# A change to a kernel

A Trainium2 kernel in raw Bass. Each change is traced through the code before it is run; then its result is given, and at the end why.

## The inputs

From the reference program:

~~~python
kernel_name = 'mk_perceiver_d2_seqx_r4_526a19'
~~~

The reference program's inputs, by name, type and shape:

~~~text
x: float32 [16, 64, 256]
ctx_1024: float32 [16, 256, 256]
fside_BxSxS2_0: float32 [16, 64, 256]
mask_BxSxS2_ik1: int32 [16, 64, 256]
L0_xattn_wq_k: float32 [256, 256]
L0_xattn_wq_b: float32 [256]
L0_xattn_wk_k: float32 [256, 256]
L0_xattn_wk_b: float32 [256]
L0_xattn_wv_k: float32 [256, 256]
L0_xattn_wv_b: float32 [256]
L0_xattn_wo_k: float32 [256, 256]
L0_xattn_wo_b: float32 [256]
L0_attn_Wq: float32 [256, 256]
L0_attn_bq: float32 [256]
L0_attn_Wk: float32 [256, 256]
L0_attn_bk: float32 [256]
L0_attn_Wv: float32 [256, 256]
L0_attn_bv: float32 [256]
L0_attn_Wr: float32 [256, 512]
L0_attn_br: float32 [512]
L0_attn_Wo: float32 [256, 256]
L0_attn_bo: float32 [256]
L0_ffn_gate_w: float32 [8, 256]
L0_ffn_gate_b: float32 [8]
L0_ffn_expert_w: float32 [8, 256, 256]
L0_ffn_expert_b: float32 [8, 256]
L1_xattn_W_q: float32 [256, 256]
L1_xattn_b_q: float32 [256]
L1_xattn_W_k: float32 [256, 256]
L1_xattn_b_k: float32 [256]
L1_xattn_W_v: float32 [256, 256]
L1_xattn_b_v: float32 [256]
L1_xattn_W_o: float32 [256, 256]
L1_xattn_b_o: float32 [256]
L1_attn_a_params: float32 [128]
L1_attn_B_w: float32 [256, 256]
L1_attn_C_w: float32 [256, 256]
L1_attn_D: float32 [256]
L1_ffn_norm1_w: float32 [256]
L1_ffn_Wq: float32 [256, 256]
L1_ffn_Wk: float32 [256, 64]
L1_ffn_Wv: float32 [256, 64]
L1_ffn_Wo: float32 [256, 256]
L1_ffn_norm2_w: float32 [256]
L1_ffn_router_w: float32 [256, 8]
L1_ffn_router_b: float32 [8]
L1_ffn_W1: float32 [8, 256, 1024]
L1_ffn_b1: float32 [8, 1024]
L1_ffn_W2: float32 [8, 256, 1024]
L1_ffn_b2: float32 [8, 1024]
L1_ffn_W3: float32 [8, 1024, 256]
L1_ffn_b3: float32 [8, 256]
~~~

## The kernel

This version passes the check below. Parts that the changes do not touch are left out, as marked.

~~~python
from contextlib import ExitStack
import numpy as np
import concourse.bass as bass
from concourse import mybir
F32 = mybir.dt.float32
F16 = mybir.dt.float16
I32 = mybir.dt.int32
U32 = mybir.dt.uint32
ALU = mybir.AluOpType
ACT = mybir.ActivationFunctionType
AX = mybir.AxisListType
P = 128
SEQS, SEQ, D = 16, 64, 256
KEYS = 256
TOKENS = SEQS * SEQ
TILES = TOKENS // P
DC = D // P
HEADS, DH = 16, 16
PAIRS = HEADS // 2
ROT = 32
EXPERTS = 8
FF = 1024
# ... lines 23 to 25 left out
PIECE = 512
PIECES = DC * 2 * FF // PIECE + FT * D // PIECE
# ... lines 28 to 41 stand in the diff
    "ffn": {"gate_w": 16, "gate_b": 8, "we": 4096, "be": 16},
    "xa1": {"wq": 512, "wk": 512, "wv": 512, "wo": 512, "bq": 2, "bk": 2, "bv": D, "bo": D},
# ... lines 44 to 50 stand in the diff
    def __init__(self, sem, base):
        self.sem, self.base = sem, base
def hold(eng, signal, n):
    if isinstance(n, int) and n <= 0:
        return
    eng.wait_ge(signal.sem, n + (signal.base + CREDIT))
# ... lines 57 to 71 left out
        self.eng, self.sem, self.n = eng, sem, 0
    def link(self, ins):
        ins.then_inc(self.sem, 1)
        self.n += 1
        self.eng.wait_ge(self.sem, self.n)
    def mark(self, ins):
        ins.then_inc(self.sem, 1)
        self.n += 1
    def join(self):
        self.eng.wait_ge(self.sem, self.n)
    def restart(self):
        if self.n:
            self.join()
            self.eng.sem_clear(self.sem)
            self.n = 0
def build(nc, t):
    ctx = ExitStack()
    with ctx:
        def sb(name, cols, dt=F32):
            return ctx.enter_context(nc.sbuf_tensor(name, [P, cols], dt))
        def sem(name):
            return ctx.enter_context(nc.semaphore(name))
        W = {}
        arena = sb("arena", RING * PIECES * PIECE)
        taken = 0
        for pack, fields in PACKS.items():
# ... lines 98 to 110 left out
        ident = W["const"]["ident"]
# ... lines 112 to 115 left out
        xn = sb("xn", D)
# ... lines 117 to 121 left out
        half = sb("half", 3)
        junk = sb("junk", D)
        probs = sb("probs", 2 * PAIRS * KEYS)
        pt = sb("pt", 2 * PAIRS * 2 * P)
        ctx_t = sb("ctx_t", 2 * DC * KEYS)
# ... lines 127 to 130 left out
        kbuf = sb("kbuf", 4 * 1024, F16)
        vbuf = sb("vbuf", 4 * 512, F16)
        qbuf = sb("qbuf", 4 * 2048, F16)
# ... lines 134 to 139 left out
        k32, q32 = kbuf[:, :].bitcast(F32), qbuf[:, :].bitcast(F32)[:, 0:512]
        v32, pt32 = vbuf[:, :].bitcast(F32), pt
        spare = qbuf[:, :].bitcast(F32)
# ... lines 143 to 156 left out
        xs = sb("xs", 2 * DC * P)
# ... lines 158 to 166 left out
        blocks, keys, turns = q32, k32[:, 0:256], k32[:, 512:1024]
# ... lines 168 to 172 left out
        hot = sb("hot", TILES * EXPERTS)
        hot2 = sb("hot2", TILES * EXPERTS)
# ... lines 175 to 177 left out
        ones = sb("ones", P)
        half_ident = sb("half_ident", P, F16)
        two = sb("two", 1)
        wb = sb("wb", DC * D)
        cg = sb("cg", DC * D)
# ... lines 183 to 190 left out
        rot2 = sb("rot2", 2 * D)
        vsum = rot
        comb = sb("comb", TILES * EXPERTS)
        combT = gateT
        wgt = sb("wgt", TILES * 4)
        ring = [arena[:, i * PIECES * PIECE:(i + 1) * PIECES * PIECE].bitcast(F16).rearrange("p (j n) -> p j n", j=PIECES)
                for i in range(RING)]
# ... lines 198 to 216 stand in the diff
        AB = ps[:, 2048:3072]
# ... lines 218 to 224 stand in the diff
            out = {}
# ... lines 226 to 242 left out
        G = {
            "ln": signals(rows_turned),
            "xa0": signals({**cross_counts, "weighted": 2 * SEQS, **each(8 * SEQS, "masked powered"), "negated": SEQS}),
            "sa": signals({**inner_counts, **each(TILES, "r_projected r_taken biased")}),
            "ffn": signals({**rows_turned, **each(TILES, "projected resid"), "expert": 16 * CHUNKS,
                            "relued": 16 * CHUNKS, "added": 14 * CHUNKS}),
# ... lines 249 to 269 left out
        routed, placed, ranked, scattered = sem("routed"), sem("placed"), sem("ranked"), sem("scattered")
        weights_in = [sem(f"weights_in{s}") for s in range(RING)]
        weights_ready, biases_in = sem("weights_ready"), sem("biases_in")
        rows_in = [sem(f"rows_in{s}") for s in range(AHEAD)]
        rows_turned_, x_taken, hidden_done, silued, gated_done = (
# ... lines 275 to 290 stand in the diff
        def value_slot(st, i):
            return tile(v32, i % 4) if st == "la" else v32[:, (i % 2) * 512:(i % 2) * 512 + D]
# ... lines 293 to 296 left out
        XA1_PIECES = 2 * INNER_STEPS + 2 * (TILES + 1)
# ... lines 298 to 304 stand in the diff
                sp.sem_inc(counter, CREDIT)
# ... lines 306 to 308 left out
            for name in ("const", "xa0"):
                sp.dma_start(W[name]["whole"], t[name]).then_inc(loaded[name][0], 16)
            def load_context(st, b):
                hold(sp, G[st]["c_split"], b - 1)
                sp.sem_inc(sp_passed, 1)
                src = t["ctx"][bass.ds(b, 1), :, :].rearrange("b p n -> (b p) n")
                sp.dma_start(contexts[b % 2], src).then_inc(ctx_loaded[b % 2], 16)
            def load_gp_turned(b):
                hold(sp, G["xa0"]["pt_dve"], 2 * b - 2)
                sp.sem_inc(sp_passed, 1)
                src = t["gp_turned"][bass.ds(b, 1), :, :].rearrange("b p n -> (b p) n")
# ... lines 320 to 345 left out
            for name in ("xa1", "la", "moe"):
                sp.dma_start(W[name]["whole"], t[name]).then_inc(loaded[name][0], 16)
# ... lines 348 to 359 left out
            for b in range(2):
# ... lines 361 to 367 stand in the diff
                pass_piece(c)
            for k in range(XA1_STEPS):
                if k == 0:
                    load_context("xa1", 2)
                if k + 3 < SEQS:
# ... lines 373 to 378 stand in the diff
                sp.dma_start(ring[e % RING], w_parts[e * PIECES:(e + 1) * PIECES, :, :].rearrange("j p n -> p j n"))\
                  .then_inc(weights_in[e % RING], 16)
            for s in range(2):
                sp.wait_ge(piece_stored[s], 16 * EXPERTS * PIECES // 2)
# ... lines 383 to 393 stand in the diff
                hold(sp, G["blocks"]["summed"], before)
                sp.sem_inc(sp_passed, 1)
# ... lines 396 to 405 stand in the diff
            def turn_rows(g, h):
# ... lines 407 to 426 left out
                last.then_inc(g["projected"].sem, 1)
# ... lines 428 to 555 left out
                    last.then_inc(g["projected"].sem, 1)
# ... lines 557 to 685 left out
                    last.then_inc(g["projected"].sem, 1)
# ... lines 687 to 791 left out
                    last.then_inc(g["projected"].sem, 1)
# ... lines 793 to 833 left out
                    last.then_inc(g["summed"].sem, 1)
# ... lines 835 to 845 left out
                    last.then_inc(g["projected"].sem, 1)
# ... lines 847 to 863 left out
                        turn_rope(k - 4)
# ... lines 865 to 889 stand in the diff
                if b >= 1:
                    pe.wait_ge(x_taken, b)
# ... lines 892 to 897 stand in the diff
                at = pe.value_load(place_of[0:1, b:b + 1], min_val=0, max_val=(RING - 1) * 2 * PIECES * PIECE)
                return e, weight_cols[:, bass.ds(at, 2 * PIECES * PIECE)]
            def hidden(b, e, weights):
                pe.wait_ge(chosen_, b + 1)
                if b >= 1:
                    pe.wait_ge(silued, 2 * b)
# ... lines 904 to 910 stand in the diff
                for j in range(4):
                    bank = S[:, j * 512:(j + 1) * 512]
                    for k in range(DC):
                        hi, lo = (block_x[:, b % 2, (2 * part + k) * P:(2 * part + k + 1) * P] for part in range(2))
                        o = (k * 4 + j) * 2 * PIECE
                        w_hi, w_lo = weights[:, o:o + PIECE], weights[:, o + PIECE:o + 2 * PIECE]
# ... lines 917 to 919 left out
                    if j % 2 == 1:
                        last.then_inc(hidden_done, 1)
            def turn_hidden(b):
                for hf in range(2):
                    pe.wait_ge(gated_done, 2 * b + hf + 1)
# ... lines 925 to 955 stand in the diff
                    down(b - 2, held[b - 2][1])
        @block.scalar
        def _(act):
# ... lines 959 to 963 left out
            def copy_turned(g, h):
                hold(act, g["turned"], h + 1)
                act.activation(XT[:, :, bass.ts(h, P)], C[:, 0:256].rearrange("p (c n) -> p c n", c=DC), ACT.Copy)\
                   .then_inc(g["xt"].sem, 1)
# ... lines 968 to 1040 left out
            def inner(st, scale):
# ... lines 1042 to 1059 left out
                def copy_rows(i):
                    hold(act, g["turned"], i + 1)
# ... lines 1062 to 1068 stand in the diff
                    hold(act, g["rstd"], i)
# ... lines 1070 to 1140 left out
            if "la" in RUN:
                inner("la", LA_SCALE)
            act.wait_ge(routed, 1)
            act.activation(wgt[:, 8:16], wgt[:, 0:8], ACT.Exp).then_inc(prep_act, 1)
            def load_rows(b):
                act.dma_start(block_rows[:, b % AHEAD, :], x_rows[b * BLOCK:(b + 1) * BLOCK, :])\
                   .then_inc(rows_in[b % AHEAD], 16)
            def take_rows(b):
# ... lines 1149 to 1171 stand in the diff
                    for hf in range(2):
                        if b >= 1:
# ... lines 1174 to 1179 stand in the diff
                        if b >= 3:
                            hold(act, G["blocks"]["summed"], b - 2)
                        r = slice(hf * 512, (hf + 1) * 512)
                        act.activation(hid[:, (b - 1) % 2, 0, r], AB[:, r], ACT.Copy).then_inc(hid_hi, 1)
# ... lines 1184 to 1186 left out
        def _(pool):
            chain = Chain(pool, pool_chain)
            for i, value in enumerate((-0.5, LN_EPS, RMS_EPS)):
                pool.memset(half[:, i:i + 1], value).then_inc(made, 1)
            pool.memset(ones[:, :], 1.0).then_inc(made, 1)
            pool.wait_ge(made, 4)
# ... lines 1193 to 1198 stand in the diff
                pool.tensor_tensor(out, temp, half[:, 0:1], ALU.pow).then_inc(g[signal].sem, 1)
# ... lines 1200 to 1242 left out
                    pool.tensor_tensor(lo, contexts[b % 2], hi, ALU.subtract).then_inc(g["c_split"].sem, 1)
# ... lines 1244 to 1294 left out
            def inner(st):
                g, w, prev = G[st], W[st], G[PREV[st]]
                pool.wait_ge(*loaded[st])
                for k in range(INNER_STEPS):
# ... lines 1299 to 1301 left out
                    if live(k, 3, TILES):
                        if st == "sa":
                            root_of_variance(g, k - 3)
                        else:
                            inverse_root(g, k - 3, 2, mv[:, 0:1], "squared", "rstd", rstd2[:, (k - 3) % 2:(k - 3) % 2 + 1])
                            pool.tensor_tensor(tile(x, k - 3), tile(x, k - 3), tile(xn_all, k - 3), ALU.add)\
                                .then_inc(g["summed_up"].sem, 1)
# ... lines 1309 to 1315 stand in the diff
                    else:
# ... lines 1317 to 1323 left out
            if "sa" in RUN:
                inner("sa")
                pool.wait_ge(*loaded["xa1"])
# ... lines 1327 to 1416 left out
            pool.wait_ge(cleared, 16)
            pool.wait_ge(routed, 3)
# ... lines 1419 to 1432 stand in the diff
            K = W["const"]
# ... lines 1434 to 1442 left out
            def add_output(g, h, src):
# ... lines 1444 to 1446 left out
                dve.tensor_tensor(tile(x, h), src, tile(x, h), ALU.add).then_inc(g["resid"].sem, 1)
# ... lines 1448 to 1641 left out
                        chain.mark(dve.tensor_scalar(part, both[b][:, :, 0, :], K["par_x"][:, 0:1], None, ALU.mult))
# ... lines 1643 to 1694 left out
            def by_tile(v):
                return v.rearrange("p (t e) -> p t e", e=8)
            def tiles_of(row):
                return row.unsqueeze(1).broadcast_to([P, TILES, 8])
# ... lines 1699 to 1718 left out
                    chain.mark(dve.tensor_tensor(by_tile(dst[:, :]), tiles_of(K["iota"][:, 0:8]),
                                                 by_tile(topf[:, :])[:, :, rank:rank + 1].broadcast_to([P, TILES, 8]),
                                                 ALU.is_equal))
# ... lines 1722 to 1728 left out
                dve.tensor_tensor(bec[:, :].rearrange("p (e f) -> p e f", e=8), w["be"].rearrange("p (e f) -> p e f", e=8),
                                  counts[:, :].unsqueeze(2).broadcast_to([P, 8, 2]), ALU.mult).then_inc(prep_dve, 1)
# ... lines 1731 to 1743 left out
                    dve.tensor_tensor(total, total, relu[:, a % 4, :], ALU.add).then_inc(g["added"].sem, 1)
# ... lines 1745 to 1770 left out
            if "ssm" in RUN:
# ... lines 1772 to 1789 left out
                for k in range(TILES + 3):
                    if live(k, 3, TILES):
                        i = k - 3
                        hold(dve, g["rstd"], i + 1)
                        dve.tensor_scalar(tile(xn_all, i), tile(x, i), mv_pair[:, 2 * (i % 4):2 * (i % 4) + 1],
                                          rstd_pair[:, i % 4:i % 4 + 1], ALU.subtract, ALU.mult).then_inc(g["normed"].sem, 1)
# ... lines 1796 to 1806 left out
                    if live(k, 2, TILES):
                        i = k - 2
                        add_output(g, i, S[:, 1024 + (i % 2) * 512:1024 + (i % 2) * 512 + D])
# ... lines 1810 to 1815 stand in the diff
            dve.wait_ge(*loaded["moe"])
            dve.wait_ge(prep_mm, 6)
            chain.link(dve.tensor_tensor(by_tile(logit[:, :]), by_tile(S[:, 768:832]), tiles_of(w["router_b"]), ALU.add))
# ... lines 1819 to 1827 left out
            tops, found = by_tile(top[:, :]), by_tile(topf[:, :])
            for rank, dst in ((0, hot), (1, hot2)):
# ... lines 1830 to 1836 stand in the diff
            dve.wait_ge(ranked, 1)
            above, blocks_of, ends, starts = route[:, 128:192], route[:, 72:80], route[:, 80:88], route[:, 88:96]
            chain.link(dve.tensor_tensor(by_tile(above), S[:, 1024:1032].unsqueeze(2).broadcast_to([P, 8, 8]),
                                         tiles_of(K["steps"]), ALU.is_gt))
# ... lines 1841 to 1849 stand in the diff
            chain.link(dve.tensor_scalar(owners, owners, float(EXPERTS - 1), None, ALU.min))
# ... lines 1851 to 1853 left out
            chain.link(dve.tensor_scalar(sixth, owners, float(2 * RING), -RING * slot_cols, ALU.is_ge, ALU.mult))
# ... lines 1855 to 1904 stand in the diff
                        dve.wait_ge(silued, 2 * b + hf + 1)
# ... lines 1906 to 1914 stand in the diff
                        if b >= 3:
# ... lines 1916 to 1939 stand in the diff
    p = np.arange(P)
    c = {"ident": np.eye(P)}
    par = (p[:, None] // DH) % 2 == np.arange(2)[None, :]
    c["par_x"] = par
# ... lines 1944 to 1950 stand in the diff
    c["halves"] = (p % 32)[:, None] // EXPERTS == np.arange(2)[None, :]
# ... lines 1952 to 1954 left out
    half = D // 2
# ... lines 1956 to 1973 left out
def pack(name, parts):
    fields = PACKS[name]
    return np.ascontiguousarray(np.concatenate(
        [np.asarray(parts[f]).reshape(P, fields[f]).astype(np.float32, copy=False) for f in fields], axis=1))
def lay_out(v):
# ... lines 1979 to 1996 left out
    by_tile = lambda r: r.reshape(-1, 2, 4, 2, ROT).transpose(0, 1, 3, 2, 4).reshape(-1, 4 * P)
# ... lines 1998 to 2010 left out
    wk = f["Wk"].reshape(D, 4, DH)[:, groups].reshape(D, D)
# ... lines 2012 to 2024 stand in the diff
        .reshape(EXPERTS * PIECES, P, PIECE)
    return {n: np.ascontiguousarray(a) for n, a in out.items()}
def program(nc, arrays):
# ... lines 2028 to 2037 stand in the diff
    from concourse.bass_utils import run_bass_kernel_spmd as run
    nc = bacc.Bacc("TRN2", target_bir_lowering=False, num_devices=1)
# ... lines 2040 to 2044 stand in the diff
~~~

## The check

Each version is built for the chip and then run in the instruction-level simulator with its race detector on. The run must end, and the outputs must be finite and agree with the reference within bounds. A version can fail by a data race, a semaphore race, a deadlock, NaN or inf, wrong values, a read of memory that it has not written, or a refusal by the build. The simulator fills memory that was never written with NaN and refuses most reads of bytes that still belong to an earlier tile. The race detector takes semaphore waits and drains, with what follows from them, as order. Queue order serves between TensorE's matmuls and transposes, except in the row-tile case below; on another engine it does not order a compute instruction's write after an earlier compute instruction's read, whatever the distance. It also counts as data races, when nothing orders them, two engines on one PSUM bank and 32-partition quadrant, reads included; two matmuls from different row tiles of one tiling mode into one bank and quadrant; and two Pool instructions in which different Q7 cores both read or both write the same 16 partitions, the cores being counted from each operand's start partition. A wait on an engine's compute instruction covers its earlier compute instructions. Most reads of SBUF or PSUM bytes last written under another tensor's name are refused, padding included.

## Change 1, to the kernel above

~~~diff
--- before.py
+++ after.py
@@ -28,14 +28,16 @@
 BLOCK = 128
 BLOCKS = (2 * TOKENS + EXPERTS * (BLOCK - 1)) // BLOCK
 RING = 3
-AHEAD = 8
+AHEAD = 7
+FAST = 3
+ROW = 2 * D + 8
 LN_EPS, RMS_EPS = 1e-5, 1e-6
 CREDIT = 1
 BIG = 3.0e38
 INNER_STEPS = TILES + 4
 SA_SCALE, LA_SCALE = (DH + ROT) ** -0.5, DH ** -0.5
 PACKS = {
-    "const": {"ident": P, "par_x": 2, "par_s": 2, "par_o": 32, "iota": 24, "causal": SEQ, "tri": P, "cos": P, "sin": P,
+    "const": {"ident": P, "par_x": 2, "par_s": 2, "par_o": 32, "iota": P, "ids": TILES, "junk": 1, "causal": SEQ, "tri": P, "cos": P, "sin": P,
               "before": P, "steps": 8, "lane": 1, "halves": 2},
     "xa0": {"wq": 512, "wk": 512, "wv": 512, "wo": 512, "bq": 2, "bk": 2, "bv": D, "bo": D},
     "sa": {"wq": 512, "wk": 512, "wr": 1024, "wv": 512, "wo": 512, "bq": 4, "bk": 2, "br": 4, "bv": D, "bo": D},
@@ -44,7 +46,7 @@
     "ssm": {"bw": 512, "ct": 512, "a": 1, "d": DC},
     "four": {"fwd": 512, "inv": 512, "sines": P},
     "la": {"wq": 512, "wk": 512, "wv": 512, "wo": 512, "norm1": D, "norm2": D},
-    "moe": {"router_w": 16, "router_b": 8, "b3": D},
+    "moe": {"router_w": 16, "router_b": 8},
 }
 STAGED = ("xa0", "sa", "ffn", "xa1", "ssm", "four", "la")
 class Signal:
@@ -198,19 +200,28 @@
         weight_cols = arena[:, :].bitcast(F16)
         piece_in = sb("piece_in", 2 * PIECE)
         piece_out = sb("piece_out", 4 * PIECE, F16)
-        row_parts = [probs[:, o:o + 1024].bitcast(F16) for o in (1024, 3072)]
+        half_before, half_ones = sb("half_before", P, F16), sb("half_ones", P, F16)
+        row_regions = [probs[:, 1024:1804], probs[:, 3072:3852], pt[:, 3072:3852]]
+        def row_part(i):
+            at = i // 3 * (ROW // 2)
+            return row_regions[i % 3][:, at:at + ROW // 2].bitcast(F16)
         slots, owner = neg[:, 64:64 + 2 * TILES].bitcast(U32), neg[:, 0:24].bitcast(I32)
         place_of, ends_of = neg[:, 24:48].bitcast(I32), neg[:, 48:56].bitcast(I32)
-        block_rows = qbuf[:, 4096:4096 + AHEAD * 2 * D].rearrange("p (s n) -> p s n", s=AHEAD)
+        block_rows = qbuf[:, 4096:4096 + AHEAD * ROW].rearrange("p (s n) -> p s n", s=AHEAD)
+        row_tags = spare[:, 2048:2048 + AHEAD * ROW // 2].rearrange("p (s n) -> p s n", s=AHEAD)[:, :, D:D + 4]
         block_x = qbuf[:, 2048:2048 + 2 * 512].rearrange("p (s n) -> p s n", s=2)
         gated = ctx_t
-        hidden_rows = probs[:, 0:2 * FF].rearrange("p (s n) -> p s n", s=2)
+        hidden_rows = [probs[:, o:o + FF] for o in (0, 2048)]
+        one_hot = [b[:, :].bitcast(F16).rearrange("p (t n) -> p t n", n=BLOCK) for b in (xs, rot2, wb)]
         hid = pt[:, :].bitcast(F16)[:, 0:4 * FF].rearrange("p (s a n) -> p s a n", s=2, a=2)
-        choice = vbuf[:, 1024:1024 + 2 * BLOCK].rearrange("p (s n) -> p s n", s=2)
-        bias_rows, bias_rest, biases = qbuf[:, 0:512], probs[:, 2048:2560], probs[:, 2560:3072]
+        choice = vbuf[:, 1024:1024 + 4 * BLOCK].rearrange("p (s n) -> p s n", s=4)
+        bias_rows, bias_rest, biases = cg[:, :].bitcast(F16)[:, 0:768], probs[:, 2048:2816], ctx_t[:, 0:768]
         block_out = vbuf[:, :].bitcast(F32)[:, 0:2 * D].rearrange("p (s n) -> p s n", s=2)
-        fetched = pt[:, :].rearrange("p (s n) -> p s n", n=D)
         route = kbuf[:, :].bitcast(F32)[:, 64:704]
+        tags = k32[:, 736:768].rearrange("p (t n) -> p t n", n=4)
+        row_weight, is_first, is_empty = k32[:, 768:772], k32[:, 772:773], k32[:, 773:774]
+        row_of = k32[:, 776:780].bitcast(U32)
+        near = [k32[:, 784 + i * 8:792 + i * 8] for i in range(5)]
         owners = route[:, 96:120]
         ps = ctx.enter_context(nc.psum_tensor("ps", [P, 8 * 512], F32))
         S = ps[:, 0:2048]
@@ -218,7 +229,7 @@
         M = ps[:, 3072:3584]
         C = ps[:, 3584:4096]
         sums = [ps[:, o:o + D] for o in (3072, 3584)]
-        turned_rows = M[:, 0:256].bitcast(F16)
+        turned_rows, gathered = M[:, 0:256].bitcast(F16), M
         block_sums = C[:, 0:D]
         shared = {}
         def signals(counts):
@@ -275,16 +286,14 @@
             sem(n) for n in ("block_turned", "block_x", "block_hidden", "block_silu", "block_gated"))
         biases_split, chosen_, h_turned, hid_hi, hid_lo, out_taken = (
             sem(n) for n in ("biases_split", "block_chosen", "block_h_turned", "block_hid_hi", "block_hid_lo", "block_taken"))
-        out_stored = [sem(f"out_stored{s}") for s in range(2)]
-        fetch_done = [sem(f"fetch_done{s}") for s in range(TILES)]
-        finished, cleared = sem("finished"), sem("cleared")
+        x_stored, prepared, added, hot_ready = (sem(n) for n in ("x_stored", "row_prepared", "rows_added", "hot_ready"))
+        cleared = sem("cleared")
         dve_chain, pool_chain = sem("dve_chain"), sem("pool_chain")
         dve_passed, pool_passed, act_passed, sp_passed = (sem(e + "_passed") for e in ("dve", "pool", "act", "sp"))
         made = sem("made")
         prep_mm, prep_dve, prep_act = sem("prep_mm"), sem("prep_dve"), sem("prep_act")
         tables, logits_taken = sem("tables"), sem("logits_taken")
         turn_tables, d_spread = sem("turn_tables"), sem("d_spread")
-        stored = sem("stored")
         block = ctx.enter_context(nc.Block())
         def tile(ap, h):
             return ap[:, bass.ts(h, D)]
@@ -298,7 +307,7 @@
         XA1_STEPS = SEQS + 1
         LA_PIECES = XA1_PIECES + 2 * XA1_STEPS
         LA_EXTRA = EXPERTS * PIECES - LA_PIECES - INNER_STEPS
-        w_parts, x_rows, y_rows = t["w_parts"], t["x_rows"], t["y_rows"]
+        w_parts, x_rows = t["w_parts"], t["x_rows"]
         @block.sync
         def _(sp):
             for counter, _ in shared.values():
@@ -361,7 +370,7 @@
                 load_context("xa1", b)
             sp.wait_ge(made, 6)
             sp.dma_start(x_rows.rearrange("(b p) n -> p b n", p=BLOCK),
-                         piece_out[:, 0:2 * D].unsqueeze(1).broadcast_to([BLOCK, BLOCKS, 2 * D])).then_inc(cleared, 16)
+                         piece_out[:, 0:ROW].unsqueeze(1).broadcast_to([BLOCK, BLOCKS, ROW])).then_inc(cleared, 16)
             load_piece(0)
             load_piece(1)
             for c in range(XA1_PIECES):
@@ -373,6 +382,8 @@
                     load_context("xa1", k + 3)
                 pass_piece(XA1_PIECES + 2 * k)
                 pass_piece(XA1_PIECES + 2 * k + 1)
+            hold(sp, G["xa1"]["c_split"], SEQS)
+            sp.dma_start(biases, t["b12"]).then_inc(biases_in, 16)
             for c in range(LA_PIECES, EXPERTS * PIECES):
                 pass_piece(c)
             def load_expert(e):
@@ -383,11 +394,17 @@
             load_expert(0)
             load_expert(1)
             hold(sp, G["la"]["xt"], TILES)
-            sp.dma_start(biases, t["b12"]).then_inc(biases_in, 16)
             load_expert(2)
+            hold(sp, G["la"]["summed_up"], TILES)
+            sp.dma_start(t["out"][0:TOKENS, :].rearrange("(i p) n -> p i n", p=P),
+                         x[:, :].rearrange("p (i n) -> p i n", n=D)).then_inc(x_stored, 16)
+            sp.dma_start(t["out"][TOKENS:TOKENS + P, :], x[:, 0:D]).then_inc(x_stored, 16)
             for e in range(RING):
                 sp.wait_ge(weights_in[e], 16)
                 sp.sem_inc(weights_ready, 1)
+            sp.wait_ge(scattered, 16 * 2 * TILES)
+            for b in range(AHEAD):
+                sp.dma_start(block_rows[:, b, :], x_rows[b * BLOCK:(b + 1) * BLOCK, :]).then_inc(rows_in[b], 16)
             sp.wait_ge(routed, 2)
             for e in range(RING, EXPERTS):
                 before = sp.value_load(ends_of[0:1, e - RING:e - RING + 1], min_val=0, max_val=BLOCKS)
@@ -396,10 +413,7 @@
                 load_expert(e)
                 sp.wait_ge(weights_in[e % RING], 16 * (e // RING + 1))
                 sp.sem_inc(weights_ready, 1)
-            for i in range(TILES):
-                sp.wait_ge(finished, i + 1)
-                sp.dma_start(t["out"][:, i * D:(i + 1) * D], x[:, i * D:(i + 1) * D]).then_inc(stored, 16)
-            sp.wait_ge(stored, 16 * TILES)
+            sp.wait_ge(added, 16 * BLOCKS)
         @block.tensor
         def _(pe):
             pe.wait_ge(*loaded["const"])
@@ -865,25 +879,15 @@
             if "la" in RUN:
                 inner("la")
             w = W["moe"]
+            pe.wait_ge(made, 8)
             pe.wait_ge(prep_dve, 6)
-            chosen = route[:, 0:64]
-            pe.matmul(S[:, 512:576], W["const"]["before"], chosen, start=True, stop=False)
+            chosen = kbuf[:, 128:192]
+            pe.matmul(S[:, 512:576], half_before[:, :], chosen, start=True, stop=False)
             for i in range(TILES - 1):
                 later = chosen[:, i * 8:(i + 1) * 8].unsqueeze(1).broadcast_to([P, TILES - 1 - i, 8])
-                pe.matmul(S[:, 512 + (i + 1) * 8:576].rearrange("p (t e) -> p t e", e=8), ones[:, :], later,
+                pe.matmul(S[:, 512 + (i + 1) * 8:576].rearrange("p (t e) -> p t e", e=8), half_ones[:, :], later,
                           start=False, stop=i == TILES - 2)
-            pe.matmul(S[:, 1024:1032], ones[:, :], route[:, 64:72], start=True, stop=True).then_inc(ranked, 1)
-            pe.wait_ge(prep_dve, 7)
-            for i in range(TILES):
-                last = pe.transpose(AB[0:8, i * P:(i + 1) * P], comb[:, i * 8:(i + 1) * 8], ident)
-            last.then_inc(prep_mm, 1)
-            pe.wait_ge(prep_dve, 8)
-            for i in range(TILES):
-                if i >= 2:
-                    pe.wait_ge(prep_dve, 8 + i - 1)
-                pe.matmul(sums[i % 2], combT[0:8, i * P:(i + 1) * P], w["b3"][0:8, :],
-                          start=True, stop=True).then_inc(prep_mm, 1)
-            pe.wait_ge(prep_dve, 8 + TILES)
+            pe.matmul(S[:, 1024:1032], half_ones[:, :], kbuf[:, 192:200], start=True, stop=True).then_inc(ranked, 1)
             ident16 = half_ident[:, :]
             def turn_block(b):
                 pe.wait_ge(rows_in[b % AHEAD], 16 * (b // AHEAD + 1))
@@ -892,6 +896,15 @@
                 for q in range(4):
                     last = pe.transpose(turned_rows[:, q * P:(q + 1) * P],
                                         block_rows[:, b % AHEAD, q * P:(q + 1) * P], ident16)
+                last.then_inc(rows_turned_, 1)
+            def gather(b):
+                pe.wait_ge(hot_ready, b + 1)
+                if b >= 1:
+                    pe.wait_ge(x_taken, b)
+                for q in range(4):
+                    for i in range(TILES):
+                        last = pe.matmul(gathered[:, q * P:(q + 1) * P], row_part(i)[:, q * P:(q + 1) * P],
+                                         one_hot[b][:, i, :], start=i == 0, stop=i == TILES - 1)
                 last.then_inc(rows_turned_, 1)
             def find_weights(b):
                 e = pe.value_load(owner[0:1, b:b + 1], min_val=0, max_val=EXPERTS - 1)
@@ -904,7 +917,7 @@
                     pe.wait_ge(gated_done, 2 * b)
                 for j in range(4):
                     r = slice(32 * j, 32 * j + 32)
-                    pe.matmul(S[:, j * 512:(j + 1) * 512], choice[r, b % 2, :], bias_rows[r, :],
+                    pe.matmul(S[:, j * 512:(j + 1) * 512], choice[r, b % 4, :], bias_rows[r, 0:512],
                               start=True, stop=False, skip_group_check=True)
                 pe.wait_ge(x_taken, b + 1)
                 pe.wait_ge(weights_ready, e + 1)
@@ -925,31 +938,36 @@
                     if b >= 1:
                         pe.wait_ge(hid_lo, 2 * b - 1 + hf)
                     for f in range(4 * hf, 4 * hf + 4):
-                        last = pe.transpose(AB[:, f * P:(f + 1) * P], hidden_rows[:, b % 2, f * P:(f + 1) * P], ident)
+                        last = pe.transpose(AB[:, f * P:(f + 1) * P], hidden_rows[b % 2][:, f * P:(f + 1) * P], ident)
                     last.then_inc(h_turned, 1)
             def down(b, weights):
                 pe.wait_ge(hid_lo, 2 * b + 2)
                 if b >= 1:
                     pe.wait_ge(out_taken, b)
+                pe.matmul(block_sums, choice[0:32, b % 4, :], bias_rows[0:32, 512:768], start=True, stop=False)
                 for f in range(FT):
                     hi, lo = (hid[:, b % 2, part, f * P:(f + 1) * P] for part in range(2))
                     o = (8 + f // 2) * 2 * PIECE + (f % 2) * D
                     w_hi, w_lo = weights[:, o:o + D], weights[:, o + PIECE:o + PIECE + D]
-                    pe.matmul(block_sums, hi, w_hi, start=f == 0, stop=False)
+                    pe.matmul(block_sums, hi, w_hi, start=False, stop=False)
                     pe.matmul(block_sums, lo, w_hi, start=False, stop=False)
                     last = pe.matmul(block_sums, hi, w_lo, start=False, stop=f == FT - 1)
                 last.then_inc(G["blocks"]["summed"].sem, 1)
-            pe.wait_ge(made, 5)
+            hold(pe, G["la"]["row_lo"], TILES)
+            gather(0)
             pe.wait_ge(routed, 2)
             pe.wait_ge(biases_split, 1)
-            turn_block(0)
             held = {}
             for b in range(BLOCKS + 2):
-                if b + 1 < BLOCKS:
+                if FAST < b + 1 < BLOCKS:
                     turn_block(b + 1)
                 if b < BLOCKS:
                     held[b] = find_weights(b)
                     hidden(b, *held[b])
+                if b + 1 < FAST:
+                    gather(b + 1)
+                if b + 1 == FAST:
+                    turn_block(b + 1)
                 if 1 <= b <= BLOCKS:
                     turn_hidden(b - 1)
                 if b >= 2:
@@ -1062,7 +1080,7 @@
                     act.activation(XT[:, :, i * P:(i + 1) * P], C[:, 256:512].rearrange("p (c n) -> p c n", c=DC),
                                    ACT.Copy).then_inc(g["xt"].sem, 1)
                 def take_high(i):
-                    act.activation(row_parts[i % 2][:, (i // 2) * 2 * D:(i // 2) * 2 * D + D], xn[:, :], ACT.Copy)\
+                    act.activation(row_part(i)[:, 0:D], xn[:, :], ACT.Copy)\
                        .then_inc(g["row_hi"].sem, 1)
                 def square(i):
                     hold(act, g["resid"], i + 1)
@@ -1149,23 +1167,19 @@
                 act.wait_ge(rows_turned_, b + 1)
                 if b >= 2:
                     act.wait_ge(hidden_done, 2 * b - 2)
-                act.activation(block_x[:, b % 2, :], turned_rows, ACT.Copy).then_inc(x_taken, 1)
+                act.activation(block_x[:, b % 2, :], gathered if b < FAST else turned_rows, ACT.Copy).then_inc(x_taken, 1)
+            def take_sums(b):
+                hold(act, G["blocks"]["summed"], b + 1)
+                act.wait_ge(prepared, 2 * b + 2)
+                if b >= 2:
+                    act.wait_ge(added, 16 * (b - 1))
+                act.activation(block_out[:, b % 2, :], block_sums, ACT.Copy, scale=row_weight[:, b % 4:b % 4 + 1])\
+                   .then_inc(out_taken, 1)
                 if b + AHEAD < BLOCKS:
                     load_rows(b + AHEAD)
-            def take_sums(b):
-                hold(act, G["blocks"]["summed"], b + 1)
-                if b >= 2:
-                    act.wait_ge(out_stored[b % 2], 16 * (b // 2))
-                act.activation(block_out[:, b % 2, :], block_sums, ACT.Copy).then_inc(out_taken, 1)
-                act.wait_ge(out_taken, b + 1)
-                act.dma_start(y_rows[b * BLOCK:(b + 1) * BLOCK, :], block_out[:, b % 2, :])\
-                   .then_inc(out_stored[b % 2], 16)
-            act.wait_ge(scattered, 16 * 2 * TILES)
-            for b in range(AHEAD):
-                load_rows(b)
             take_rows(0)
             for b in range(BLOCKS + 2):
-                if b + 1 < BLOCKS:
+                if FAST < b + 1 < BLOCKS:
                     take_rows(b + 1)
                 if b < BLOCKS:
                     act.wait_ge(hidden_done, 2 * b + 1)
@@ -1174,6 +1188,8 @@
                             act.wait_ge(gated_done, 2 * b - 1 + hf)
                         r = slice(hf * 512, (hf + 1) * 512)
                         act.activation(gated[:, r], S[:, r], ACT.Silu).then_inc(silued, 1)
+                if b + 1 <= FAST:
+                    take_rows(b + 1)
                 if 1 <= b <= BLOCKS:
                     for hf in range(2):
                         act.wait_ge(h_turned, 2 * b - 1 + hf)
@@ -1193,6 +1209,8 @@
             pool.wait_ge(*loaded["const"])
             pool.tensor_copy(half_ident[:, :], ident).then_inc(made, 1)
             pool.memset(piece_out[:, 0:2 * PIECE], 0.0).then_inc(made, 1)
+            pool.tensor_copy(half_before[:, :], W["const"]["before"]).then_inc(made, 1)
+            pool.tensor_copy(half_ones[:, :], ones[:, :]).then_inc(made, 1)
             def inverse_root(g, h, eps, source, waited, signal, out=rstd[:, :], temp=var[:, :]):
                 hold(pool, g[waited], h + 1)
                 chain.link(pool.tensor_tensor(temp, source, half[:, eps:eps + 1], ALU.add))
@@ -1309,7 +1327,7 @@
                     if live(k, 4, TILES) and st == "la":
                         i = k - 4
                         hold(pool, g["row_hi"], i + 1)
-                        own = row_parts[i % 2][:, (i // 2) * 2 * D:(i // 2 + 1) * 2 * D]
+                        own = row_part(i)[:, 0:2 * D]
                         pool.tensor_tensor(own[:, D:], xn[:, :], own[:, 0:D], ALU.subtract).then_inc(g["row_lo"].sem, 1)
                     if st == "sa":
                         pieces = range(2 * k, 2 * k + 2)
@@ -1419,14 +1437,14 @@
             for i in range(TILES):
                 for rank in range(2):
                     pool.indirect_dma_start(x_rows[:, :], bass.IndirectOffsetOnAxis(ap=slots[:, 2 * i + rank:2 * i + rank + 1], axis=0),
-                                            row_parts[i % 2][:, i // 2 * 2 * D:(i // 2 + 1) * 2 * D], None).then_inc(scattered, 16)
-            for s in range(2):
-                pool.wait_ge(out_stored[s], 16 * ((BLOCKS + 1 - s) // 2))
-            for i in range(TILES):
-                for rank in range(2):
-                    pool.indirect_dma_start(fetched[:, 2 * i + rank, :], None, y_rows[:, :],
-                                            bass.IndirectOffsetOnAxis(ap=slots[:, 2 * i + rank:2 * i + rank + 1], axis=0))\
-                        .then_inc(fetch_done[i], 16)
+                                            row_part(i), None).then_inc(scattered, 16)
+            pool.wait_ge(x_stored, 32)
+            for b in range(BLOCKS):
+                pool.wait_ge(out_taken, b + 1)
+                if b >= 1:
+                    pool.wait_ge(added, 16 * b)
+                pool.indirect_dma_start(t["out"][:, :], bass.IndirectOffsetOnAxis(ap=row_of[:, b % 4:b % 4 + 1], axis=0),
+                                        block_out[:, b % 2, :], None, compute_op=ALU.add).then_inc(added, 16)
         @block.vector
         def _(dve):
             chain = Chain(dve, dve_chain)
@@ -1810,6 +1828,14 @@
                         chain.link(dve.bn_stats(stat6[:, :], tile(x, i)))
                         dve.bn_aggr(mv_pair[:, 2 * (i % 4):2 * (i % 4) + 2], stat6[:, :]).then_inc(g["stats"].sem, 1)
                     chain.restart()
+            hold(dve, G["ssm"]["projected"], TILES)
+            dve.wait_ge(biases_in, 16)
+            chain.link(dve.tensor_copy(bias_rows, biases))
+            chain.link(dve.tensor_tensor(bias_rest, biases, bias_rows, ALU.subtract))
+            chain.link(dve.tensor_scalar(bias_rest, bias_rest, K["halves"][:, 1:2], None, ALU.mult))
+            dve.scalar_tensor_tensor(out=bias_rows, in0=bias_rows, scalar=K["halves"][:, 0:1], in1=bias_rest,
+                                     op0=ALU.mult, op1=ALU.add).then_inc(biases_split, 1)
+            dve.wait_ge(biases_split, 1)
             if "la" in RUN:
                 inner("la", LA_SCALE)
             w = W["moe"]
@@ -1830,7 +1856,7 @@
                 chain.mark(dve.tensor_tensor(by_tile(dst[:, :]), tiles_of(K["iota"][:, 0:8]),
                                              found[:, :, rank:rank + 1].broadcast_to([P, TILES, 8]), ALU.is_equal))
             chain.join()
-            chosen, per_tile = route[:, 0:64], route[:, 64:72]
+            chosen, per_tile = kbuf[:, 128:192], kbuf[:, 192:200]
             chain.link(dve.tensor_tensor(chosen, hot[:, :], hot2[:, :], ALU.add))
             dve.tensor_reduce(per_tile, chosen.rearrange("p (t e) -> p e t", e=8), AX.X, ALU.add).then_inc(prep_dve, 1)
             dve.tensor_tensor(wgt[:, 0:8], tops[:, :, 1], tops[:, :, 0], ALU.subtract).then_inc(routed, 1)
@@ -1841,9 +1867,33 @@
             chain.link(dve.tensor_reduce(blocks_of, by_tile(above), AX.X, ALU.add))
             chain.link(dve.tensor_tensor_scan(ends, ones[:, 0:8], blocks_of, 0.0, ALU.mult, ALU.add))
             chain.mark(dve.tensor_tensor(starts, ends, blocks_of, ALU.subtract))
+            place = route[:, 384:448]
+            chain.join()
+            chain.link(dve.scalar_tensor_tensor(out=by_tile(place), in0=tiles_of(starts), scalar=float(BLOCK),
+                                                in1=by_tile(S[:, 512:576]), op0=ALU.mult, op1=ALU.add))
+            spots = route[:, 576:592].rearrange("p (t r) -> p t r", r=2)
+            for rank, src in ((0, hot), (1, hot2)):
+                picked = route[:, 448 + rank * 64:512 + rank * 64]
+                chain.link(dve.tensor_tensor(picked, place, src[:, :], ALU.mult))
+                chain.mark(dve.tensor_reduce(spots[:, :, rank], by_tile(picked), AX.X, ALU.add))
+            chain.join()
+            def spread_spots(b):
+                apart, first_at, second_at, mine, at = near
+                chain.mark(dve.tensor_scalar(first_at, spots[:, :, 0], float(-BLOCK * b), None, ALU.add))
+                chain.mark(dve.tensor_scalar(second_at, spots[:, :, 1], float(-BLOCK * b), None, ALU.add))
+                chain.link(dve.tensor_tensor(apart, spots[:, :, 0], spots[:, :, 1], ALU.subtract))
+                chain.link(dve.scalar_tensor_tensor(out=mine, in0=first_at, scalar=float(BLOCK), in1=apart,
+                                                    op0=ALU.is_lt, op1=ALU.mult))
+                if b >= 1:
+                    chain.link(dve.scalar_tensor_tensor(out=mine, in0=first_at, scalar=0.0, in1=mine,
+                                                        op0=ALU.is_ge, op1=ALU.mult))
+                chain.link(dve.tensor_tensor(at, mine, second_at, ALU.add))
+                dve.tensor_tensor(one_hot[b], K["iota"].unsqueeze(1).broadcast_to([P, TILES, BLOCK]),
+                                  at.unsqueeze(2).broadcast_to([P, TILES, BLOCK]), ALU.is_equal).then_inc(hot_ready, 1)
+            spread_spots(0)
             past = route[:, 192:384]
             chain.link(dve.tensor_tensor(by_tile(past), ends.unsqueeze(1).broadcast_to([P, 24, 8]),
-                                         K["iota"].unsqueeze(2).broadcast_to([P, 24, 8]), ALU.is_le))
+                                         K["iota"][:, 0:24].unsqueeze(2).broadcast_to([P, 24, 8]), ALU.is_le))
             chain.link(dve.tensor_reduce(route[:, 96:120], by_tile(past), AX.X, ALU.add))
             third, sixth = route[:, 592:616], route[:, 616:640]
             slot_cols = float(2 * PIECES * PIECE)
@@ -1855,50 +1905,45 @@
             chain.link(dve.tensor_tensor(third, third, sixth, ALU.add))
             dve.scalar_tensor_tensor(out=place_of[:, :], in0=owners, scalar=slot_cols, in1=third,
                                      op0=ALU.mult, op1=ALU.add).then_inc(routed, 1)
-            dve.wait_ge(routed, 2)
-            place = route[:, 384:448]
-            chain.link(dve.scalar_tensor_tensor(out=by_tile(place), in0=tiles_of(starts), scalar=float(BLOCK),
-                                                in1=by_tile(S[:, 512:576]), op0=ALU.mult, op1=ALU.add))
-            spots = route[:, 576:592].rearrange("p (t r) -> p t r", r=2)
-            for rank, src in ((0, hot), (1, hot2)):
-                picked = route[:, 448 + rank * 64:512 + rank * 64]
-                chain.link(dve.tensor_tensor(picked, place, src[:, :], ALU.mult))
-                chain.mark(dve.tensor_reduce(spots[:, :, rank], by_tile(picked), AX.X, ALU.add))
+            def choose_biases(b):
+                if b >= 4:
+                    hold(dve, G["blocks"]["summed"], b - 3)
+                dve.tensor_scalar(choice[:, b % 4, :], owners[:, b:b + 1].broadcast_to([P, P]), K["lane"], None,
+                                  ALU.is_equal).then_inc(chosen_, 1)
+            choose_biases(0)
+            dve.wait_ge(prep_act, 2)
+            chain.mark(dve.tensor_copy(tags[:, :, 0], K["ids"]))
+            chain.mark(dve.tensor_copy(tags[:, :, 1], found[:, :, 0]))
+            chain.link(dve.tensor_scalar(wgt[:, 16:24], wgt[:, 8:16], 1.0, None, ALU.add))
+            chain.link(dve.reciprocal(wgt[:, 24:32], wgt[:, 16:24]))
+            chain.link(dve.tensor_tensor(tags[:, :, 3], wgt[:, 8:16], wgt[:, 24:32], ALU.mult))
+            chain.link(dve.tensor_tensor(tags[:, :, 2], wgt[:, 24:32], tags[:, :, 3], ALU.subtract))
+            for r, region in enumerate(row_regions):
+                own = (TILES + 2 - r) // 3
+                chain.mark(dve.tensor_copy(region.rearrange("p (t n) -> p t n", n=ROW // 2)[:, 0:own, D:D + 4],
+                                           tags[:, r::3, :]))
             chain.join()
             dve.tensor_copy(slots[:, :], route[:, 576:592]).then_inc(routed, 1)
-            dve.wait_ge(prep_act, 2)
-            chain.link(dve.tensor_scalar(wgt[:, 16:24], wgt[:, 8:16], 1.0, None, ALU.add))
-            chain.link(dve.reciprocal(wgt[:, 24:32], wgt[:, 16:24]))
-            chain.link(dve.tensor_tensor(wgt[:, 16:24], wgt[:, 8:16], wgt[:, 24:32], ALU.mult))
-            for dst, wi in ((hot, 24), (hot2, 16)):
-                chain.mark(dve.tensor_tensor(by_tile(dst[:, :]), by_tile(dst[:, :]),
-                                             wgt[:, wi:wi + 8].unsqueeze(2).broadcast_to([P, 8, 8]), ALU.mult))
-            chain.join()
-            dve.tensor_tensor(comb[:, :], hot[:, :], hot2[:, :], ALU.add).then_inc(prep_dve, 1)
-            dve.wait_ge(prep_mm, 7)
-            dve.tensor_copy(combT[0:8, :], AB[0:8, 0:TOKENS]).then_inc(prep_dve, 1)
-            hold(dve, G["la"]["summed_up"], TILES)
-            for i in range(TILES):
-                dve.wait_ge(prep_mm, 8 + i)
-                dve.tensor_tensor(tile(x, i), sums[i % 2], tile(x, i), ALU.add).then_inc(prep_dve, 1)
-            dve.wait_ge(prep_dve, 8 + TILES)
             chain.restart()
-            dve.wait_ge(scattered, 16 * 2 * TILES)
-            dve.wait_ge(biases_in, 16)
-            chain.link(dve.tensor_copy(bias_rows, biases))
-            chain.link(dve.tensor_tensor(bias_rest, biases, bias_rows, ALU.subtract))
-            chain.link(dve.tensor_scalar(bias_rest, bias_rest, K["halves"][:, 1:2], None, ALU.mult))
-            dve.scalar_tensor_tensor(out=bias_rows, in0=bias_rows, scalar=K["halves"][:, 0:1], in1=bias_rest,
-                                     op0=ALU.mult, op1=ALU.add).then_inc(biases_split, 1)
-            def choose_biases(b):
-                if b >= 2:
-                    dve.wait_ge(hidden_done, 2 * b - 2)
-                dve.tensor_scalar(choice[:, b % 2, :], owners[:, b:b + 1].broadcast_to([P, P]), K["lane"], None,
-                                  ALU.is_equal).then_inc(chosen_, 1)
-            choose_biases(0)
-            for b in range(BLOCKS + 1):
+            def prepare(b):
+                dve.wait_ge(rows_in[b % AHEAD], 16 * (b // AHEAD + 1))
+                if b >= 4:
+                    dve.wait_ge(out_taken, b - 3)
+                    dve.wait_ge(added, 16 * (b - 3))
+                tag, s = row_tags[:, b % AHEAD, :], b % 4
+                chain.mark(dve.tensor_tensor(is_first, tag[:, 1:2], owners[:, b:b + 1], ALU.is_equal))
+                chain.link(dve.tensor_scalar(is_empty, tag[:, 0:1], 0.0, K["junk"], ALU.is_equal, ALU.mult))
+                dve.tensor_scalar(row_weight[:, s:s + 1], tag[:, 2:3], is_first, tag[:, 3:4], ALU.mult, ALU.add)\
+                   .then_inc(prepared, 1)
+                dve.scalar_tensor_tensor(out=row_of[:, s:s + 1], in0=is_empty, scalar=-1.0, in1=tag[:, 0:1],
+                                         op0=ALU.add, op1=ALU.add).then_inc(prepared, 1)
+                dve.wait_ge(prepared, 2 * b + 2)
+                chain.restart()
+            for b in range(BLOCKS + 2):
                 if b + 1 < BLOCKS:
                     choose_biases(b + 1)
+                if b + 1 < FAST:
+                    spread_spots(b + 1)
                 if b < BLOCKS:
                     dve.wait_ge(hidden_done, 2 * b + 2)
                     for hf in range(2):
@@ -1906,9 +1951,9 @@
                         if b >= 2:
                             dve.wait_ge(h_turned, 2 * b - 3 + hf)
                         r = slice(hf * 512, (hf + 1) * 512)
-                        dve.tensor_tensor(hidden_rows[:, b % 2, r], S[:, 1024 + hf * 512:1024 + (hf + 1) * 512], gated[:, r],
+                        dve.tensor_tensor(hidden_rows[b % 2][:, r], S[:, 1024 + hf * 512:1024 + (hf + 1) * 512], gated[:, r],
                                           ALU.mult).then_inc(gated_done, 1)
-                if b >= 1:
+                if 1 <= b <= BLOCKS:
                     for hf in range(2):
                         r = slice(hf * 512, (hf + 1) * 512)
                         dve.wait_ge(hid_hi, 2 * b - 1 + hf)
@@ -1916,24 +1961,14 @@
                             hold(dve, G["blocks"]["summed"], b - 2)
                         dve.tensor_tensor(hid[:, (b - 1) % 2, 1, r], AB[:, r], hid[:, (b - 1) % 2, 0, r],
                                           ALU.subtract).then_inc(hid_lo, 1)
-            weights = wgt[:, 16:32].rearrange("p (r t) -> p r t", r=2)
-            for i in range(TILES):
-                dve.wait_ge(fetch_done[i], 32)
-                xt = tile(x, i)
-                chain.link(dve.scalar_tensor_tensor(out=xt, in0=fetched[:, 2 * i, :], scalar=weights[:, 1, i:i + 1],
-                                                    in1=xt, op0=ALU.mult, op1=ALU.add))
-                dve.scalar_tensor_tensor(out=xt, in0=fetched[:, 2 * i + 1, :], scalar=weights[:, 0, i:i + 1],
-                                         in1=xt, op0=ALU.mult, op1=ALU.add).then_inc(finished, 1)
+                if b >= 2:
+                    prepare(b - 2)
 def channels_first(w):
     return w.reshape(DC, P, -1).transpose(1, 0, 2)
 def column(b):
     return b.reshape(DC, P).T
 def rows(b):
     return np.broadcast_to(b, (P, b.shape[-1]))
-def padded(a):
-    out = np.zeros((P, a.shape[1]), a.dtype)
-    out[:a.shape[0]] = a
-    return out
 def by_parity(wo):
     return wo.reshape(PAIRS, 2, DH, D).transpose(0, 2, 1, 3).reshape(P, 2, D)
 def constants():
@@ -1944,7 +1979,9 @@
     c["par_o"] = p[:, None] // SEQ == np.arange(2 * DH)[None, :] // DH
     rot_par = ((p[:, None] - 2 * DH) // ROT) % 2 == np.arange(2)[None, :]
     c["par_s"] = np.where(p[:, None] < 2 * DH, par, rot_par)
-    c["iota"] = np.tile(np.arange(24), (P, 1))
+    c["iota"] = np.tile(np.arange(P), (P, 1))
+    c["ids"] = np.arange(TILES)[None, :] * P + p[:, None] + 1
+    c["junk"] = (TOKENS + 1 + p)[:, None]
     c["steps"] = np.tile(BLOCK * np.arange(8), (P, 1))
     c["before"] = p[:, None] < p[None, :]
     c["lane"] = np.where(p % 32 < 2 * EXPERTS, p % EXPERTS, -1)[:, None]
@@ -2012,13 +2049,13 @@
     wv = f["Wv"].reshape(D, 4, DH)[:, groups].reshape(D, D)
     out["la"] = pack("la", {"wq": channels_first(f["Wq"]), "wk": channels_first(wk), "wv": channels_first(wv),
                             "wo": channels_first(f["Wo"]), "norm1": rows(f["norm1_w"]), "norm2": rows(f["norm2_w"])})
-    biases = np.zeros((4, 32, 512), np.float32)
+    biases = np.zeros((4, 32, 768), np.float32)
     for half in range(2):
-        biases[:, half * EXPERTS:(half + 1) * EXPERTS] = \
+        biases[:, half * EXPERTS:(half + 1) * EXPERTS, 512:] = f["b3"]
+        biases[:, half * EXPERTS:(half + 1) * EXPERTS, 0:512] = \
             np.concatenate([f["b1"], f["b2"]], axis=1).reshape(EXPERTS, 4, 512).transpose(1, 0, 2)
-    out["b12"] = biases.reshape(P, 512)
-    out["moe"] = pack("moe", {"router_w": channels_first(f["router_w"]), "router_b": rows(f["router_b"]),
-                              "b3": padded(f["b3"])})
+    out["b12"] = biases.reshape(P, 768)
+    out["moe"] = pack("moe", {"router_w": channels_first(f["router_w"]), "router_b": rows(f["router_b"])})
     both = np.concatenate([f["W1"], f["W2"]], axis=2).reshape(EXPERTS, DC, P, 4, PIECE).transpose(0, 1, 3, 2, 4)
     w3 = f["W3"].reshape(EXPERTS, FT // 2, 2, P, D).transpose(0, 1, 3, 2, 4)
     out["w"] = np.concatenate([both.reshape(EXPERTS, 8, P, PIECE), w3.reshape(EXPERTS, 4, P, PIECE)], axis=1)\
@@ -2028,10 +2065,9 @@
     t = {}
     for name, a in arrays.items():
         t[name] = nc.dram_tensor(f"in_{name}", a.shape, mybir.dt.from_np(a.dtype), kind="ExternalInput").ap()
-    t["out"] = nc.dram_tensor("out_x", (P, TILES * D), F32, kind="ExternalOutput").ap()
+    t["out"] = nc.dram_tensor("out_x", (TOKENS + P, D), F32, kind="ExternalOutput").ap()
     t["w_parts"] = nc.dram_tensor("w_parts", (EXPERTS * PIECES, P, 2 * PIECE), F16).ap()
-    t["x_rows"] = nc.dram_tensor("x_rows", (BLOCKS * BLOCK, 2 * D), F16).ap()
-    t["y_rows"] = nc.dram_tensor("y_rows", (BLOCKS * BLOCK, D), F32).ap()
+    t["x_rows"] = nc.dram_tensor("x_rows", (BLOCKS * BLOCK, ROW), F16).ap()
     build(nc, t)
 def kernel(**inputs):
     import concourse.bacc as bacc
@@ -2040,5 +2076,4 @@
     arrays = lay_out({n: np.asarray(a) for n, a in inputs.items()})
     program(nc, arrays)
     r = run(nc, [{f"in_{n}": a for n, a in arrays.items()}], core_ids=[0])
-    return np.ascontiguousarray(
-        r.results[0]["out_x"].reshape(P, TILES, D).transpose(1, 0, 2).reshape(SEQS, SEQ, D))
+    return np.ascontiguousarray(r.results[0]["out_x"][:TOKENS].reshape(SEQS, SEQ, D))
~~~

### Trace

1. Hunks in order:
 - Constants: AHEAD 8 to 7, FAST=3, ROW=520; `const` gains `ids`, `junk` and a wider `iota`; `moe` loses `b3`.
 - Buffers: three row regions, `row_tags`, `one_hot` in xs/rot2/wb, `choice` with 4 slots, `bias_rows` in cg, `biases` in ctx_t, small fields in kbuf; `gathered` is bank M.
 - Semaphores: `x_stored`, `prepared`, `added`, `hot_ready` replace twelve others.
 - SP: earlier bias load, x stored to out, first 7 row blocks loaded, final wait on `added`.
 - PE: fp16 ranking, `gather`, b3 bias inside `down`.
 - ACT: `take_sums` scales by `row_weight` and loads the next rows.
 - Pool: two extra copies, 520-wide scatter, accumulate scatter to out.
 - DVE: bias split moved before la, `spread_spots`, tags, `prepare`; the combine stage goes.
 - Host: biases 768 wide, out (1152, 256).

2. Bounds. qbuf has 8192 fp16 columns; `block_rows` ends at 4096+7*520=7736. `row_tags` starts at fp32 column 2048 with pitch 260, the same rows, and takes 256:260, which are fp16 512:520. The regions are 3*260=780 wide: probs 1024:1804 and 3072:3852, pt 3072:3852. `hidden_rows` takes probs 0:1024 and 2048:3072; `hid` takes pt 0:2048. Nothing overlaps. kbuf in fp32: route 64:704, tags 736:768, weights 768:772, flags 772 and 773, row_of 776:780, near 784:824. `choice` is vbuf 1024:1536 and `block_out` is fp16 0:1024.

3. Space in bytes per partition: half_before and half_ones +512, iota +416, ids and junk +36, b3 -1024. The net is -60.

4. Row mapping. i=0,3,6 go to region 0, 1,4,7 to region 1, 2,5 to region 2. `own = (TILES + 2 - r) // 3` gives 3, 3, 2, and `tags[:, r::3, :]` has 3, 3, 2 rows. The tag bytes (fp16 512:520) are apart from those `gather` reads (0:512), so DVE writing tags beside PE reading rows is no overlap.

5. Does gather give what the transpose gave? lhsT is 128 tokens by 128 features, rhs is tokens by slots, so out is feature by slot, quarter q at q*128: the old layout. Each quarter's eight matmuls end before the next start in bank M; the Trainium skill on PSUM says a start clears bits over the bank but not data, so finished quarters stay.

6. `spread_spots`: block 0, first_at<128 gives mine=s0-s1, so at=first_at; otherwise at=second_at. Blocks 1 and 2 also multiply by first_at>=0. A token's two experts differ, so both spots never share a block. Positions out of 0..127 match no iota. Marks precede a link, so each reader follows a wait; `at` is rewritten only after later links have passed the one-hot compare.

7. Who orders gather? `hold(pe, G["la"]["row_lo"], TILES)` covers rows (Pool held row_hi), `hot_ready` b+1 covers the one-hot, `x_taken` b frees M. ACT reads M after `rows_turned_` b+1. PE order of these increments: gather 0,1,2, then turn_block 3 and on; ACT takes 1..3 late in iterations 0..2 and 4 early in iteration 3, matching PE.

8. Semaphore `made`: the memset of piece_out is the sixth, the new copies the seventh and eighth, read behind `pe.wait_ge(made, 8)`. SP's wait for 6 still covers the memset. 520 columns fit the 1024 zeroed, so the tags of empty rows are zero.

9. Deadlock trial. DVE iteration 10: choose_biases(11) needs summed 8, i.e. down(7), PE iteration 9. That needs out_taken 7, i.e. take_sums(6), ACT iteration 8, which needs prepared 14 from DVE iteration 8 and added 16*5. prepare(8) needs out_taken 5 and added 80, both of block 4. ACT take_sums(8) needs prepared 18, at the end of DVE iteration 10, after hid_hi that ACT issued earlier in iteration 10. No cycle.

10. Start: SP waits scattered 256 before its rows. The scatter needs routed 3, which DVE gives after choose_biases(0) and prep_act 2, with no need of SP. Weights 0..2 were marked ready earlier. The last DVE iteration, b=24, gives prepare(22); take_sums(22) and the Pool add follow; SP waits 368.

11. Row slot reuse: load_rows(b+7) follows `prepared` 2b+2 (a marked tag compare, its linked successor and both last readers precede it on DVE) and the transposes of block b, seen by take_rows(b). Rows 0..2 are read only for tags. Closed.

12. `row_of` slot b%4: prepare(b) waits added 16*(b-3), which includes block b-4's DMA. block_out b%2: added 16*(b-1) includes block b-2. `choice` b%4: summed b-3 includes down(b-4), its last reader.

13. Output: Pool waits `x_stored` 32, the full count of both stores, and each add waits for the previous one. The skill's DMA page warns that repeated indices and overlapping accumulates lose additions. Within a block tokens are unique; empty slots go to TOKENS+p, one per partition: -1 + TOKENS+1+p. Their weight is 0 because all tags are 0. Accumulate from Pool is legal.

14. Weights: tag2=p0-p1, tag3=p1; first gives p0, else p1. b3 comes in through bias_rows 512:768, hi at lane 0..7 and lo at 8..15, before the scaling. This matches p*(expert+b3). The 32-row matmul starts the C group and the full ones add, like the printed hidden pattern.

15. Bias timing: `biases` into ctx_t follows xa1 c_split 16, gated overwrites it only after the split. Whether ssm or xa1's matmuls use ctx_t, or four uses cg later, lies in left-out lines; the added hold on ssm projected guards DVE's writes. What la does in pt 3072:3852 is also left out.

16. Legality: `tensor_reduce(per_tile, ...)` now adds into fp16, as kbuf 192:200 is fp16. Does a low-precision check stop it? Values are at most 8, exact in fp16, so the numbers hold. Whether the builder refuses a DVE sum into fp16, or an unseen line permits it, is not settled by the printed code; the Trainium skill does not say. The ACT Copy with a [128,1] scale fits the engine's affine form.

17. Semaphore clears: `chain.restart` joins before the clear on the same engine. `routed` loses its DVE wait, but all three increments are DVE's, in order.

18. Weighing: every traced order, slot and value closes. The riskiest new access is the accumulate into out, closed by `pool.wait_ge(added, 16 * b)` and `x_stored` 32. The fp16 reduction is the one open place, a possible build refusal; the left-out lives of pt and cg come next. The forecast is a pass with real doubt.

Verdict before the run: it passes the check (chance of passing: 60 in 100).

### Result

The version was refused by the build.

~~~text
ValueError: Not accumulating in float32! This might be a precision bug. Fix or silence `with nc.allow_low_precision(reason=...):`
  line 2077, in kernel: program(nc, arrays)
  line 2071, in program: build(nc, t)
  line 1448, in build: @block.vector
  line 1861, in _: dve.tensor_reduce(per_tile, chosen.rearrange("p (t e) -> p e t", e=8), AX.X, ALU.add).then_inc(prep_dve, 1)
~~~

## Trying a fix

Step 16 found this fault: `per_tile`, now `kbuf[:, 192:200]`, is fp16, so the add reduction at line 1861 is refused as not accumulating in float32. The repair can sum into fp32, then convert for the fp16 ranking matmul. The other printed reductions write fp32.

~~~diff
--- before.py
+++ after.py
@@ -1859,5 +1859,6 @@
             chosen, per_tile = kbuf[:, 128:192], kbuf[:, 192:200]
             chain.link(dve.tensor_tensor(chosen, hot[:, :], hot2[:, :], ALU.add))
-            dve.tensor_reduce(per_tile, chosen.rearrange("p (t e) -> p e t", e=8), AX.X, ALU.add).then_inc(prep_dve, 1)
+            chain.link(dve.tensor_reduce(route[:, 64:72], chosen.rearrange("p (t e) -> p e t", e=8), AX.X, ALU.add))
+            dve.tensor_copy(per_tile, route[:, 64:72]).then_inc(prep_dve, 1)
             dve.tensor_tensor(wgt[:, 0:8], tops[:, :, 1], tops[:, :, 0], ALU.subtract).then_inc(routed, 1)
             dve.wait_ge(ranked, 1)
~~~

The sum now lands in fp32 `route[:, 64:72]`, its old place, clear of `chosen` and `per_tile` at `route` columns 0:36 and of `blocks_of` at 72:80. `chain.link` orders the copy after it, and `prep_dve` keeps its count, so `ranked` still follows. Counts up to 8 are exact in fp16. The refusal stopped the build early, so a later refusal, or a race over the left-out lives of `pt`, `cg` and `ctx_t`, may still show. Chance of passing: 66 in 100.

The patched version produced NaN or inf.

~~~text
NonfiniteError: probs has 9 nan elements, 0.013521634615384616%
~~~

### A second try, on top of the first

The first fault is gone: the build passes, and a fault that it hid now shows. Nine of a share of 0.013521634615384616% makes 66560 elements, 128 by 520, the scatter source `row_part(i)` in `probs`. Its fp16 columns 512:520 hold four fp32 tags. Each weight's low half is arbitrary bits, and an fp16 exponent of all ones comes up in about 1 of 32; two weights on 128 partitions give about eight. `ROW = 2 * D + 8` and the 520-wide scatter set it off. The values are sound, only the element type is wrong. Rows can move as fp32 words: the tags are finite, and two finite fp16 halves never form an fp32 exponent of all ones. The `block_rows` loads read the same bytes as fp16, so both, the clearing DMA and `x_rows` change too.

~~~diff
--- before.py
+++ after.py
@@ -203,11 +203,14 @@
         half_before, half_ones = sb("half_before", P, F16), sb("half_ones", P, F16)
         row_regions = [probs[:, 1024:1804], probs[:, 3072:3852], pt[:, 3072:3852]]
+        def row_words(i):
+            at = i // 3 * (ROW // 2)
+            return row_regions[i % 3][:, at:at + ROW // 2]
         def row_part(i):
-            at = i // 3 * (ROW // 2)
-            return row_regions[i % 3][:, at:at + ROW // 2].bitcast(F16)
+            return row_words(i).bitcast(F16)
         slots, owner = neg[:, 64:64 + 2 * TILES].bitcast(U32), neg[:, 0:24].bitcast(I32)
         place_of, ends_of = neg[:, 24:48].bitcast(I32), neg[:, 48:56].bitcast(I32)
         block_rows = qbuf[:, 4096:4096 + AHEAD * ROW].rearrange("p (s n) -> p s n", s=AHEAD)
-        row_tags = spare[:, 2048:2048 + AHEAD * ROW // 2].rearrange("p (s n) -> p s n", s=AHEAD)[:, :, D:D + 4]
+        block_words = spare[:, 2048:2048 + AHEAD * ROW // 2].rearrange("p (s n) -> p s n", s=AHEAD)
+        row_tags = block_words[:, :, D:D + 4]
         block_x = qbuf[:, 2048:2048 + 2 * 512].rearrange("p (s n) -> p s n", s=2)
         gated = ctx_t
@@ -371,5 +374,6 @@
             sp.wait_ge(made, 6)
             sp.dma_start(x_rows.rearrange("(b p) n -> p b n", p=BLOCK),
-                         piece_out[:, 0:ROW].unsqueeze(1).broadcast_to([BLOCK, BLOCKS, ROW])).then_inc(cleared, 16)
+                         piece_out[:, :].bitcast(F32)[:, 0:ROW // 2].unsqueeze(1)
+                         .broadcast_to([BLOCK, BLOCKS, ROW // 2])).then_inc(cleared, 16)
             load_piece(0)
             load_piece(1)
@@ -405,5 +409,5 @@
             sp.wait_ge(scattered, 16 * 2 * TILES)
             for b in range(AHEAD):
-                sp.dma_start(block_rows[:, b, :], x_rows[b * BLOCK:(b + 1) * BLOCK, :]).then_inc(rows_in[b], 16)
+                sp.dma_start(block_words[:, b, :], x_rows[b * BLOCK:(b + 1) * BLOCK, :]).then_inc(rows_in[b], 16)
             sp.wait_ge(routed, 2)
             for e in range(RING, EXPERTS):
@@ -1162,5 +1166,5 @@
             act.activation(wgt[:, 8:16], wgt[:, 0:8], ACT.Exp).then_inc(prep_act, 1)
             def load_rows(b):
-                act.dma_start(block_rows[:, b % AHEAD, :], x_rows[b * BLOCK:(b + 1) * BLOCK, :])\
+                act.dma_start(block_words[:, b % AHEAD, :], x_rows[b * BLOCK:(b + 1) * BLOCK, :])\
                    .then_inc(rows_in[b % AHEAD], 16)
             def take_rows(b):
@@ -1438,5 +1442,5 @@
                 for rank in range(2):
                     pool.indirect_dma_start(x_rows[:, :], bass.IndirectOffsetOnAxis(ap=slots[:, 2 * i + rank:2 * i + rank + 1], axis=0),
-                                            row_part(i), None).then_inc(scattered, 16)
+                                            row_words(i), None).then_inc(scattered, 16)
             pool.wait_ge(x_stored, 32)
             for b in range(BLOCKS):
@@ -2069,5 +2073,5 @@
     t["out"] = nc.dram_tensor("out_x", (TOKENS + P, D), F32, kind="ExternalOutput").ap()
     t["w_parts"] = nc.dram_tensor("w_parts", (EXPERTS * PIECES, P, 2 * PIECE), F16).ap()
-    t["x_rows"] = nc.dram_tensor("x_rows", (BLOCKS * BLOCK, ROW), F16).ap()
+    t["x_rows"] = nc.dram_tensor("x_rows", (BLOCKS * BLOCK, ROW // 2), F32).ap()
     build(nc, t)
 def kernel(**inputs):
~~~

All DMAs of these rows now see 260 fp32 words over the same bytes, so no type cast arises, offsets and counts stay, and the finite check still examines every word. The PE reads only fp16 columns 0:512, and the DVE reads the tags as fp32. What remains is whatever the stopped run had not reached: the accumulating scatter into `out`, the later gathers, and races in left-out lives of the shared buffers. Chance of passing: 73 in 100.

The patched version passed the check.

The pass confirms both cures together: the ranking total is summed in fp32, and the rows move as fp32 words. The patched version was not run on a chip. The second try moves the same bytes to the same places and changes only the type under which the finite check, still on, reads them. The rows that it moves and the values that are read from them are the same as without it, so it only quiets the check: the reported NaN elements were halves of sound fp32 tags. Nothing of the change is given up. The first try adds one DVE copy. No hunk of the second try was tested alone.

## Why change 1 failed

The builder refuses a summing reduction whose output is not float32, unless `nc.allow_low_precision` permits it; this rule comes from the message. Before the change the total went to `route[:, 64:72]`, and `route` is a `bitcast(F32)` view of `kbuf`. The type is judged, not the range of the values.

The second rule comes from the second run and is one of the check: the simulator's finite check judges a DMA's data in the element type under which the DMA reads it, even where the bytes belong to sound values of another type. Before the change the scattered rows were `2 * D` wide and held only fp16 values.

On a chip. The build refuses this version, so no program exists and nothing reaches a chip.

The trace in hindsight. Step 16 stopped short. It found the right line, "`tensor_reduce(per_tile, ...)` now adds into fp16", then left the question open: "is not settled by the printed code". Step 18 set it aside as "a possible build refusal" and forecast a pass.

Exactness of the values was given weight that a type check does not give it. The check lists "a refusal by the build" among the failures, and step 16 itself asked "Does a low-precision check stop it?". No `allow_low_precision` stands around the printed call. That should have outweighed the schedule checks, since the build comes before any of them.

The trace also missed the second fault. Steps 2 and 4 place the fp32 tags at fp16 columns 512:520, and step 4 asks only whether bytes overlap. No step asks under which type the 520-wide scatter reads them.

The patched version passed with the schedule of the change: the runs contradict none of the slot and semaphore counts in the other steps.

To carry over. When a change moves the output of a `tensor_reduce` with `ALU.add` to a view whose type is not float32, check the output's type against the builder's float32-accumulation check, even where every sum would be exact. When it packs fp32 fields into fp16 rows, check the type under which each DMA reads them, because the finite check judges the data in that type.
